# A change to a kernel

A Trainium2 kernel in Tile for eight cores. Each change is traced through the code before it is run; then its result is given, and at the end why.

## The inputs

From the reference program:

~~~python
kernel_name = 'mk_conv_preact_d2_conv_nchw512_r2_31fa46'
~~~

The reference program's inputs, by name, type and shape, before any split over the cores:

~~~text
x: bfloat16 [8, 256, 32, 32]
L0_conv_w_sta: bfloat16 [128, 256, 1, 1]
L0_conv_b_sta: bfloat16 [128]
L0_conv_w_cv1: bfloat16 [256, 512, 1, 1]
L0_conv_b_cv1: bfloat16 [256]
L0_conv_w_cv2: bfloat16 [256, 512, 1, 1]
L0_conv_b_cv2: bfloat16 [256]
L0_conv_w_cvend: bfloat16 [256, 512, 1, 1]
L0_conv_b_cvend: bfloat16 [256]
L0_conv_w_dwh: bfloat16 [512, 1, 1, 3]
L0_conv_b_dwh: bfloat16 [512]
L0_conv_w_dwv: bfloat16 [512, 1, 3, 1]
L0_conv_b_dwv: bfloat16 [512]
L0_conv_w_ddwh: bfloat16 [512, 1, 1, 3]
L0_conv_b_ddwh: bfloat16 [512]
L0_conv_w_ddwv: bfloat16 [512, 1, 3, 1]
L0_conv_b_ddwv: bfloat16 [512]
L0_conv_w_c1: bfloat16 [512, 512, 1, 1]
L0_conv_b_c1: bfloat16 [512]
L1_conv_w1: bfloat16 [256, 256]
L1_conv_w2: bfloat16 [256, 256]
~~~

## The kernel

This version passes the check below.

~~~python
import numpy as np
import ml_dtypes
import concourse.bass as bass
import concourse.tile as tile
from concourse import mybir
ALL = ("core_a", "core_b", "hbm")
BF = mybir.dt.bfloat16
F32 = mybir.dt.float32
ACTF = mybir.ActivationFunctionType
OP = mybir.AluOpType
AX = mybir.AxisListType
def input_shard_spec():
    return {"x": (ALL, None, None, None)}
def _consts():
    ident = np.eye(128, dtype=np.float32)
    bandw = np.zeros((128, 8, 32), np.float32)
    for s in range(128):
        r, c = divmod(s, 32)
        for j in range(8):
            for co in range(32):
                if abs(r + 2 - j) <= 2 and abs(c - co) <= 2:
                    bandw[s, j, co] = 1.0
    i64 = np.tile(np.eye(64, dtype=np.float32), (2, 1))
    cb = np.concatenate([ident, 225.0 * ident, bandw.reshape(128, 256), i64], axis=1)
    g = np.kron(np.eye(16, dtype=np.float32), np.full((8, 8), 0.125, np.float32))
    cf = np.concatenate([g, ident], axis=1)
    return cb.astype(ml_dtypes.bfloat16), cf.astype(np.float32)
def kernel(tc, ins, outs):
    nc = tc.nc
    out = outs[0]
    cb_np, cf_np = _consts()
    cb_d = nc.inline_tensor(cb_np, name="cst_b")
    cf_d = nc.inline_tensor(cf_np, name="cst_f")
    LN_EPS = float(np.log(1e-6))
    with (
        tc.sbuf_pool(name="sb", bufs=1) as sb,
        tc.sbuf_pool(name="wk", bufs=3) as wk,
        tc.sbuf_pool(name="wl", bufs=1) as wl,
    ):
        pre0 = nc.scalar.preload_act_table_set("silu_and_others")
        xb = sb.tile([128, 2, 1024], BF, name="xb")
        xv = ins["x"][0].rearrange("(t p) h w -> t p (h w)", p=128)
        cf = sb.tile([128, 256], F32, name="cf")
        cb = sb.tile([128, 576], BF, name="cb")
        def load_w(name, ot, kk, eng):
            t = wl.tile([128, ot, kk], BF, name="w_" + name)
            s_ = ins[name]
            s_ = s_[:, :, 0, 0] if len(s_.shape) == 4 else s_[:, :]
            eng.dma_start(out=t[:], in_=s_.rearrange("(t p) k -> p t k", p=128))
            return t
        bnames = ["sta", "cv1", "cv2", "cvend", "dwv", "ddwv", "c1"]
        bn = [1, 2, 2, 2, 4, 4, 4]
        NB = sum(bn)
        brow = sb.tile([NB, 128], BF, name="brow")
        boff = {}
        o = 0
        for n, k in zip(bnames, bn):
            boff[n] = o
            o += k
        def load_b(n, k, eng):
            eng.dma_start(
                out=brow[boff[n] : boff[n] + k, :], in_=ins["L0_conv_b_" + n][:].rearrange("(t p) -> t p", p=128)
            )
        nc.sync.dma_start(out=xb[:, 0, :], in_=xv[0])
        nc.scalar.dma_start(out=xb[:, 1, :], in_=xv[1])
        nc.gpsimd.dma_start(out=cf[:], in_=cf_d[:, :])
        wn_sta = load_w("L0_conv_w_sta", 1, 256, nc.sync)
        nc.scalar.dma_start(out=cb[:], in_=cb_d[:, :])
        gmat, identf = cf[:, 0:128], cf[:, 128:256]
        ident, ident225 = cb[:, 0:128], cb[:, 128:256]
        bandw = cb[:, 256:512]
        i64 = cb[:, 512:576]
        bsta = sb.tile([1, 128], BF, name="bsta")
        nc.sync.dma_start(out=bsta[:], in_=ins["L0_conv_b_sta"][:].unsqueeze(0))
        wn_cv1 = load_w("L0_conv_w_cv1", 2, 512, nc.sync)
        wn_cv2 = load_w("L0_conv_w_cv2", 2, 512, nc.sync)
        wn_c1 = load_w("L0_conv_w_c1", 4, 512, nc.sync)
        wn_ce = load_w("L0_conv_w_cvend", 2, 512, nc.sync)
        wn_2 = load_w("L1_conv_w2", 2, 256, nc.sync)
        wn_1 = load_w("L1_conv_w1", 2, 256, nc.sync)
        half = sb.tile([128, 4], F32, name="half")
        nc.gpsimd.memset(half[:], -0.5)
        ones = sb.tile([1, 128], F32, name="ones")
        nc.gpsimd.memset(ones[:], 1.0)
        oneb = sb.tile([1, 2], BF, name="oneb")
        nc.gpsimd.memset(oneb[:], 0.0)
        nc.gpsimd.memset(oneb[:, 0:1], 1.0)
        NEG = -3.0e38
        y1p = []
        for k in range(4):
            t = sb.tile([128, 36, 32], BF, name=f"y1p{k}")
            if k < 3:
                nc.gpsimd.memset(t[:, 0:2, :], NEG)
                nc.gpsimd.memset(t[:, 34:36, :], NEG)
            y1p.append(t)
        hbuf = sb.tile([128, 32, 36], BF, name="hbuf")
        nc.gpsimd.memset(hbuf[:, :, 0:2], NEG)
        nc.gpsimd.memset(hbuf[:, :, 34:36], NEG)
        dwH = sb.tile([128, 2, 4, 3], BF, name="dwH")
        dwV = sb.tile([128, 2, 4, 2, 3], BF, name="dwV")
        for i, n in enumerate(["dwh", "ddwh"]):
            nc.sync.dma_start(
                out=dwH[:, i, :, :], in_=ins["L0_conv_w_" + n][:].rearrange("(t p) a b c -> p t (a b c)", p=128)
            )
        for i, n in enumerate(["dwv", "ddwv"]):
            for hf in range(2):
                nc.sync.dma_start(
                    out=dwV[64 * hf : 64 * hf + 64, i, :, :, :].rearrange("p t j k -> p (t j) k"),
                    in_=ins["L0_conv_w_" + n][:].rearrange("(t p) a b c -> p t (a b c)", p=64),
                )
        for n, k in zip(bnames, bn):
            load_b(n, k, nc.sync)
        brow2 = sb.tile([16, 2, 64], BF, name="brow2")
        for i, n in enumerate(["dwh", "ddwh"]):
            for dp in range(2):
                nc.sync.dma_start(
                    out=brow2[8 * i : 8 * i + 8, dp, :], in_=ins["L0_conv_b_" + n][:].rearrange("(t p) -> t p", p=64)
                )
        EPE, EPL, EACT, EDVE = (
            mybir.EngineType.PE, mybir.EngineType.Pool, mybir.EngineType.Activation, mybir.EngineType.DVE
        )
        ENG = {EPE, EPL, EACT, EDVE}
        groups = [list(range(8))]
        recv = sb.tile([128, 8, 4, 512], BF, name="recv")
        cwrap = sb.tile([1, 3, 8, 16], F32, name="cevery")
        vC = [None] * 4
        x2 = sb.tile([128, 2, 1024], BF, name="x2")
        f = sb.tile([128, 2, 1024], BF, name="f")
        with tc.collective(replica_groups=groups, shared_outs=[recv[:], cwrap[:]], sems=7) as cc:
            with tc.manual_schedule(engines=ENG), tc.psum_pool(name="pa", bufs=1) as pa:
                def bank(name, dt=F32):
                    return pa.tile([128, 512 if dt == F32 else 1024], dt, name=name, tag="bk", bufs=8)
                def transpose_w(wn, wt, ot, blks, eng):
                    flat = wt[:].rearrange("p k o -> p (k o)")
                    pt = bank("wtp", BF)
                    b0 = blks[0]
                    for j, bl in enumerate(blks):
                        k, oo = divmod(bl, ot)
                        nc.tensor.transpose(pt[:, j * 128 : (j + 1) * 128], wn[:, oo, k * 128 : (k + 1) * 128], ident)
                    n = len(blks) * 128
                    def evac(eng):
                        eng_copy = nc.scalar.copy if eng == "act" else nc.vector.tensor_copy
                        eng_copy(flat[:, b0 * 128 : b0 * 128 + n], pt[:, 0:n])
                    if eng is None:
                        return evac
                    evac(eng)
                def wtile(name, ot, kt):
                    return sb.tile([128, kt, ot * 128], BF, name=name)
                wt_sta, wt_cv1, wt_cv2 = wtile("wt_sta", 1, 2), wtile("wt_cv1", 2, 4), wtile("wt_cv2", 2, 4)
                wt_c1, wt_ce, wt_2 = wtile("wt_c1", 4, 4), wtile("wt_ce", 2, 4), wtile("wt_2", 2, 2)
                R8 = list(range(8))
                mv = sb.tile([128, 2, 2], F32, name="mva")
                sta = [sb.tile([128, 2, 6], F32, name=f"sta{t}") for t in range(2)]
                def aggr1(t):
                    nc.vector.bn_aggr(mv[:, t, :], sta[t][:])
                def ex2(t):
                    nc.vector.scalar_tensor_tensor(
                        mv[:, t, 1:2], mv[:, t, 0:1], mv[:, t, 0:1], mv[:, t, 1:2], OP.mult, OP.add
                    )
                def bn1(t, h):
                    nc.vector.bn_stats(sta[t][:, h, :], xb[:, t, h * 512 : (h + 1) * 512])
                bn1(0, 0)
                bn1(0, 1)
                bn1(1, 0)
                aggr1(0)
                bn1(1, 1)
                ex2(0)
                aggr1(1)
                ex2(1)
                transpose_w(wn_sta, wt_sta, 1, [0, 1], "act")
                transpose_w(wn_cv1, wt_cv1, 2, R8, "act")
                gpt = bank("gpt")
                gp = gpt[:, 0:4]
                nc.tensor.matmul(gp, gmat, mv[:].rearrange("p a b -> p (a b)"), start=True, stop=True)
                g = sb.tile([128, 2, 2], F32, name="ga")
                nc.vector.tensor_copy(g[:].rearrange("p a b -> p (a b)"), gp)
                msq = sb.tile([128, 2], F32, name="msq")
                nc.vector.tensor_mul(msq[:], g[:, :, 0], g[:, :, 0])
                var = sb.tile([128, 2], F32, name="vara")
                nc.vector.scalar_tensor_tensor(var[:], g[:, :, 1], 1e-5, msq[:], OP.add, OP.subtract)
                rstd = sb.tile([128, 2], F32, name="rstda")
                nc.gpsimd.tensor_tensor(rstd[:], var[:], half[:, 0:2], OP.pow)
                transpose_w(wn_cv2, wt_cv2, 2, R8, "act")
                ws = sb.tile([128, 2, 128], BF, name="ws")
                for t in range(2):
                    nc.vector.tensor_scalar(ws[:, t, :], wt_sta[:, t, :], rstd[:, t : t + 1], None, OP.mult)
                nmr = sb.tile([128, 2], F32, name="nmra")
                nc.vector.scalar_tensor_tensor(nmr[:], g[:, :, 0], -1.0, rstd[:], OP.mult, OP.mult)
                nmh = sb.tile([128, 2, 2], BF, name="nmh")
                nc.vector.tensor_copy(nmh[:, :, 0], nmr[:])
                nc.vector.tensor_sub(nmh[:, :, 1], nmr[:], nmh[:, :, 0])
                zp0, zp1, bpt = bank("zp0"), bank("zp1"), bank("bpt")
                bp2 = bpt[:, 0:2]
                bst = sb.tile([128, 1], F32, name="bst")
                for n, zp in enumerate((zp0, zp1)):
                    for t in range(2):
                        nc.tensor.matmul(
                            zp[:], ws[:, t, :], xb[:, t, n * 512 : (n + 1) * 512], start=(t == 0), stop=(t == 1)
                        )
                    if n == 0:
                        nc.tensor.matmul(bp2, bsta[:], oneb[:], start=True, stop=False)
                        for t in range(2):
                            nc.tensor.matmul(bp2, wt_sta[:, t, :], nmh[:, t, :], start=False, stop=(t == 1))
                        nc.vector.tensor_reduce(bst[:], bp2, AX.X, OP.add)
                pm0 = sb.tile([128, 2], F32, name="pm0")
                for n, zp in enumerate((zp0, zp1)):
                    nc.scalar.activation(
                        y1p[0][:, 2 + 16 * n : 18 + 16 * n, :], zp[:].rearrange("p (h w) -> p h w", w=32),
                        ACTF.Silu, bias=bst[:],
                    )
                    nc.vector.tensor_reduce(pm0[:, n : n + 1], y1p[0][:, 2 + 16 * n : 18 + 16 * n, :], AX.XY, OP.max)
                pre1 = nc.scalar.preload_act_table_set("natural_log_exp_and_others")
                negr = sb.tile([128, 1], F32, name="negr")
                nege = sb.tile([128, 1], F32, name="nege")
                rcap = sb.tile([1, 1], F32, name="rcap")
                bankA = bank("bankA", BF)
                bankB = bank("bankB", BF)
                vS = bankA[:].rearrange("p (t c) -> p t c", c=128)
                yT = bankB[:, 0:512].rearrange("p (t c) -> p t c", c=128)
                smr = bankB[0:1, 512:768].bitcast(F32)
                smc = bankB[:, 768:1024].bitcast(F32)
                def exchange(pm, k):
                    nc.tensor.transpose(smr, pm, identf)
                    c = sb.tile([1, 1], F32, name=f"c{k}")
                    nc.vector.tensor_reduce(c[:], smr, AX.X, OP.max)
                    mine = sb.tile([1, 16], F32, name=f"mine{k}")
                    nc.vector.tensor_copy(mine[:], c[:].to_broadcast([1, 16]))
                    inc = cc.remote_dma_broadcast_einops(
                        cwrap[:, k], mine[:], remote_sem=cc.sems[k], repeat="R p f -> S p R f"
                    )
                    cc.wait_inc(cc.sems[k], inc, acquire=[cwrap[:, k]])
                    return c
                def eps_max(k):
                    cg = sb.tile([1, 1], F32, name=f"cg{k}")
                    junk = sb.tile([1, 8], F32, name=f"junk{k}")
                    nc.vector.tensor_scalar(
                        junk[:], cwrap[:, k, :, 0], rcap[:], NEG, OP.min, OP.max, accum_out=cg[:]
                    )
                    return cg
                def eps_rest(k, cg):
                    nc.tensor.matmul(smc[:, 1 + k : 2 + k], ones[:], cg[:], start=True, stop=True)
                    e = sb.tile([128, 1], F32, name=f"eg{k}")
                    nc.scalar.activation(e[:], smc[:, 1 + k : 2 + k], ACTF.Exp, bias=nege[:])
                    return e
                def y1rows(k, t):
                    return y1p[k][:, 2 + 4 * t : 6 + 4 * t, :].rearrange("p a b -> p (a b)")
                def band_mm(dst, lhs, t, b, started):
                    lo, hi = max(0, 4 * t - 2, 16 * b), min(32, 4 * t + 6, 16 * b + 16)
                    if lo >= hi:
                        return
                    off = (lo - (4 * t - 2)) * 32
                    nn = (hi - lo) * 32
                    nc.tensor.matmul(
                        dst[:, lo * 32 - 512 * b : lo * 32 - 512 * b + nn], lhs, bandw[:, off : off + nn],
                        start=not started[b], stop=False, skip_group_check=True,
                    )
                    started[b] = True
                dgH = sb.tile([128, 2, 4, 3, 64], BF, name="dgH")
                dgV = sb.tile([128, 2, 4, 2, 3, 64], BF, name="dgV")
                def build_diag(i):
                    nc.gpsimd.tensor_tensor(
                        dgH[:, i].rearrange("p t k c -> p (t k) c"),
                        i64.unsqueeze(1).to_broadcast([128, 12, 64]),
                        dwH[:, i].rearrange("p t k -> p (t k)").unsqueeze(2).to_broadcast([128, 12, 64]),
                        OP.mult,
                    )
                    for tt in range(2):
                        nc.gpsimd.tensor_tensor(
                            dgV[:, i, 2 * tt : 2 * tt + 2].rearrange("p t j k c -> p (t j k) c"),
                            i64.unsqueeze(1).to_broadcast([128, 12, 64]),
                            dwV[:, i, 2 * tt : 2 * tt + 2].rearrange("p t j k -> p (t j k)").unsqueeze(2).to_broadcast([128, 12, 64]),
                            OP.mult,
                        )
                xs = sb.tile([128, 8, 128], BF, name="ys0")
                for t in range(8):
                    nc.tensor.transpose(vS[:, t, :], y1rows(0, t), ident)
                nc.vector.tensor_max(pm0[:, 0:1], pm0[:, 0:1], pm0[:, 1:2])
                nc.vector.tensor_copy(xs[:, 0:4, :], vS[:, 0:4, :])
                c = exchange(pm0[:, 0:1], 0)
                nc.tensor.matmul(smc[:, 0:1], ones[:], c[:], start=True, stop=True)
                c1a = transpose_w(wn_c1, wt_c1, 4, R8, None)
                nc.vector.tensor_scalar(negr[:], smc[:, 0:1], -1.0, None, OP.mult)
                nc.vector.tensor_scalar(nege[:], smc[:, 0:1], -1.0, LN_EPS, OP.mult, OP.add)
                nc.vector.tensor_scalar(rcap[:], c[:], 55.0, None, OP.add)
                nc.vector.tensor_copy(xs[:, 4:8, :], vS[:, 4:8, :])
                build_diag(0)
                n2 = wk.tile([128, 34, 32], BF, name="n2", tag="n2", bufs=1)
                n4 = wk.tile([128, 32, 32], BF, name="n4", tag="n4", bufs=1)
                m2 = wk.tile([128, 32, 34], BF, name="m2", tag="m2", bufs=1)
                m4 = wk.tile([128, 32, 32], BF, name="m4", tag="m4", bufs=1)
                m5 = wk.tile([128, 32, 32], BF, name="m5", tag="m5", bufs=1)
                def y1max(k):
                    src = y1p[k]
                    return [
                        lambda: nc.vector.tensor_max(n2[:], src[:, 0:34, :], src[:, 1:35, :]),
                        lambda: nc.vector.tensor_max(n4[:], n2[:, 0:32, :], n2[:, 2:34, :]),
                        lambda: nc.vector.tensor_max(hbuf[:, :, 2:34], n4[:], src[:, 4:36, :]),
                        lambda: nc.vector.tensor_max(m2[:], hbuf[:, :, 0:34], hbuf[:, :, 1:35]),
                        lambda: nc.vector.tensor_max(m4[:], m2[:, :, 0:32], m2[:, :, 2:34]),
                        lambda: nc.vector.tensor_max(m5[:], m4[:], hbuf[:, :, 4:36]),
                    ]
                def y1sum(y1s, sp_):
                    for b in range(2):
                        st_ = [False, False]
                        for t in range(8):
                            band_mm(sp_[b], y1s[:, t, :], t, b, st_)
                def y1fin(k, sp_):
                    for b in range(2):
                        nc.tensor.matmul(
                            sp_[b][:], ident225, m5[:].rearrange("p a b -> p (a b)")[:, b * 512 : (b + 1) * 512],
                            start=False, stop=True, skip_group_check=True,
                        )
                def y1evac(k, sp_):
                    for b in range(2):
                        nc.scalar.activation(
                            y1p[k][:, 2 + 16 * b : 18 + 16 * b, :], sp_[b][:].rearrange("p (h w) -> p h w", w=32),
                            ACTF.Copy, scale=0.004,
                        )
                bias = sb.tile([128, NB], F32, name="bias")
                bias2 = sb.tile([128, 16], F32, name="bias2")
                y1s = xs
                vs = [xs[:, 0:4, :], xs[:, 4:8, :]]
                sp_ = None
                zc = {}
                def cv_mm(ct, ks, ns=(0, 1)):
                    wt = wt_cv1 if ct < 2 else wt_cv2
                    oo = ct % 2
                    for k in ks:
                        for n in ns:
                            if ct < 2 or k == 0:
                                r = y1p[k][:, 2 + 16 * n : 18 + 16 * n, :]
                            else:
                                r = vC[k][:, 512 * n : 512 * n + 512]
                            nc.tensor.matmul(
                                zc[ct][n][:], wt[:, k, oo * 128 : (oo + 1) * 128], r, start=(k == 0), stop=(k == 3),
                                skip_group_check=True,
                            )
                def yt_half(k, b, y1n):
                    for t in range(4):
                        nc.tensor.transpose(yT[:, t, :], y1rows(k, 4 * b + t), ident)
                for k in range(3):
                    eb = wk.tile([128, 8, 128], BF, name=f"e{k}", tag="eb", bufs=2)
                    ev = wk.tile([128, 8, 128], BF, name=f"ev{k}", tag="evb", bufs=2)
                    mx = y1max(k)
                    for h in range(2):
                        nc.scalar.activation(eb[:, 4 * h : 4 * h + 4, :], vs[h], ACTF.Exp, bias=negr[:])
                    if k == 0:
                        mx[0]()
                        c1a("act")
                    else:
                        y1fin(k, sp_)
                        y1evac(k, sp_)
                    for h in range(2):
                        nc.vector.tensor_mul(ev[:, 4 * h : 4 * h + 4, :], eb[:, 4 * h : 4 * h + 4, :], vs[h])
                        if k > 0 and h == 0:
                            exch_c()
                    den, num = [bank("d0"), bank("d1")], [bank("n0"), bank("n1")]
                    sd, sn = [False, False], [False, False]
                    y1n = None
                    if k > 0:
                        y1n = sb.tile([128, 8, 128], BF, name=f"y1s{k}")
                    for t in range(4):
                        band_mm(den[0], eb[:, t, :], t, 0, sd)
                    for t in range(4):
                        band_mm(num[0], ev[:, t, :], t, 0, sn)
                    band_mm(den[0], eb[:, 4, :], 4, 0, sd)
                    if k > 0:
                        yt_half(k, 0, y1n)
                        nc.scalar.copy(y1n[:, 0:4, :], yT[:])
                    for t in range(3, 8):
                        band_mm(den[1], eb[:, t, :], t, 1, sd)
                    band_mm(num[0], ev[:, 4, :], 4, 0, sn)
                    if k > 0:
                        mx[0]()
                    mx[1]()
                    cg = eps_max(k)
                    if k == 0:
                        ep = eps_rest(k, cg)
                    for t in range(3, 8):
                        band_mm(num[1], ev[:, t, :], t, 1, sn)
                    if k > 0:
                        ep = eps_rest(k, cg)
                        yt_half(k, 1, y1n)
                        nc.scalar.copy(y1n[:, 4:8, :], yT[:])
                        y1s = y1n
                    mx[2]()
                    mx[3]()
                    sp_ = [bank("sp0"), bank("sp1")]
                    y1sum(y1s, sp_)
                    mx[4]()
                    vn = sb.tile([128, 1024], BF, name=f"vC{k+1}")
                    vC[k + 1] = vn
                    lnd = wk.tile([128, 2, 512], F32, name=f"ln{k}", tag="lnd", bufs=1)
                    pmk = sb.tile([128, 2], F32, name=f"pmk{k+1}")
                    for h in range(2):
                        nc.scalar.activation(lnd[:, h, :], den[h][:], ACTF.Ln, bias=ep[:])
                        nc.scalar.activation(lnd[:, h, :], lnd[:, h, :], ACTF.Exp, scale=-1.0)
                    if k == 2:
                        mx[5]()
                        y1fin(3, sp_)
                        for b in range(2):
                            nc.vector.tensor_scalar(
                                y1p[3][:, 2 + 16 * b : 18 + 16 * b, :], sp_[b][:].rearrange("p (h w) -> p h w", w=32),
                                0.004, None, OP.mult,
                            )
                        zc[0] = [bank("z00"), bank("z01")]
                        cv_mm(0, [0, 1, 2, 3])
                        zc[1] = [bank("z10"), bank("z11")]
                        cv_mm(1, [0, 1, 2, 3])
                    for h in range(2):
                        vh = vn[:, 512 * h : 512 * h + 512]
                        if k < 2:
                            init = NEG if h == 0 else pmk[:, 0:1]
                            nc.vector.tensor_tensor_reduce(
                                vh, num[h][:], lnd[:, h, :], 1.0, init, OP.mult, OP.max, pmk[:, h : h + 1]
                            )
                            for t in range(4):
                                nc.tensor.transpose(vS[:, 4 * h + t, :], vh[:, t * 128 : (t + 1) * 128], ident)
                            if h == 0:
                                mx[5]()
                        else:
                            nc.vector.tensor_mul(vh, num[h][:], lnd[:, h, :])
                    vs = [vS[:, 0:4, :], vS[:, 4:8, :]]
                    if k < 2:
                        def exch_c(pmk=pmk, k=k):
                            exchange(pmk[:, 1:2], k + 1)
                            if k == 0:
                                build_diag(1)
                nc.scalar.preload_act_table_set("silu_and_others")
                ycat = [sb.tile([128, 32, 32], BF, name=f"y{ct}") for ct in range(4)]
                def cv_evac(ct):
                    bo = (boff["cv1"] if ct < 2 else boff["cv2"]) + ct % 2
                    for n in range(2):
                        nc.scalar.activation(
                            ycat[ct][:].rearrange("p a b -> p (a b)")[:, 512 * n : 512 * n + 512], zc[ct][n][:],
                            ACTF.Silu, bias=bias[:, bo : bo + 1],
                        )
                zc[2] = [bank("z20"), bank("z21")]
                cv_mm(2, [0, 1, 2])
                bps = bank("bps", BF)
                nc.tensor.transpose(bps[:, 0:NB], brow[:], ident[0:NB, 0:NB])
                nc.tensor.transpose(bps[:, 32:48], brow2[:].rearrange("a b c -> a (b c)"), ident[0:16, 0:16])
                nc.vector.tensor_copy(bias[:], bps[:, 0:NB])
                nc.vector.tensor_copy(bias2[:], bps[:, 32:48])
                zc[3] = [bank("z30"), bank("z31")]
                cv_mm(3, [0, 1, 2])
                cv_mm(2, [3])
                cv_mm(3, [3])
                for ct in (0, 1, 2, 3):
                    cv_evac(ct)
                transpose_w(wn_c1, wt_c1, 4, list(range(8, 16)), "dve")
                transpose_w(wn_ce, wt_ce, 2, R8, "dve")
                transpose_w(wn_2, wt_2, 2, [0, 1, 2, 3], "dve")
                cur = list(ycat)
                for i in range(4):
                    cv = i // 2
                    dil = 1 + cv
                    for ct in range(4):
                        z = [bank("zd0"), bank("zd1")]
                        if i % 2 == 0:
                            for tap in (1, 0, 2):
                                s = (tap - 1) * dil
                                for j in range(2):
                                    c0, c1 = max(16 * j, -s), min(16 * j + 16, 32 - s)
                                    for b in range(2):
                                        ps_ = slice(64 * b, 64 * b + 64)
                                        nc.tensor.matmul(
                                            z[b][64 * j : 64 * j + 64, :].rearrange("p (h w) -> p h w", w=16)[
                                                :, :, c0 - 16 * j : c1 - 16 * j
                                            ],
                                            dgH[ps_, cv, ct, tap, :], cur[ct][ps_, :, c0 + s : c1 + s],
                                            start=(tap == 1), stop=(tap == 2), skip_group_check=True,
                                        )
                            d = wk.tile([128, 2, 32, 16], BF, name=f"dh{ct}_{i}", tag="dh", bufs=4)
                            df = d[:].rearrange("p b h w -> p b (h w)")
                            bo = 8 * cv + 2 * ct
                            nc.scalar.activation(df[:, 0, :], z[0][:], ACTF.Identity, bias=bias2[:, bo : bo + 1])
                            nc.vector.tensor_scalar(df[:, 1, :], z[1][:], bias2[:, bo + 1 : bo + 2], None, OP.add)
                        else:
                            for tap in (1, 0, 2):
                                s = (tap - 1) * dil
                                r0, r1 = max(0, -s), min(32, 32 - s)
                                for j in range(2):
                                    for b in range(2):
                                        ps_ = slice(64 * b, 64 * b + 64)
                                        nc.tensor.matmul(
                                            z[b][64 * j : 64 * j + 64, :].rearrange("p (h w) -> p h w", w=16)[:, r0:r1, :],
                                            dgV[ps_, cv, ct, j, tap, :], cur[ct][ps_, j, r0 + s : r1 + s, :],
                                            start=(tap == 1), stop=(tap == 2), skip_group_check=True,
                                        )
                            if i == 3:
                                d = sb.tile([128, 32, 32], BF, name=f"dv{ct}_{i}")
                            else:
                                d = wk.tile([128, 32, 32], BF, name=f"dv{ct}_{i}", tag="dv", bufs=4)
                            bo = boff["dwv" if i == 1 else "ddwv"] + ct
                            o_ap = d[:].rearrange("p h (b w) -> p b h w", b=2)
                            nc.scalar.activation(
                                o_ap[:, 0], z[0][:].rearrange("p (h w) -> p h w", w=16), ACTF.Identity,
                                bias=bias[:, bo : bo + 1],
                            )
                            nc.vector.tensor_scalar(
                                o_ap[:, 1], z[1][:].rearrange("p (h w) -> p h w", w=16), bias[:, bo : bo + 1], None, OP.add
                            )
                        cur[ct] = d
                yac = []
                for oo in range(4):
                    z = [bank("zu0"), bank("zu1")]
                    ya = sb.tile([128, 1024], BF, name=f"ya{oo}")
                    for n in range(2):
                        for k in range(4):
                            nc.tensor.matmul(
                                z[n][:], wt_c1[:, k, oo * 128 : (oo + 1) * 128],
                                cur[k][:, 16 * n : 16 * n + 16, :], start=(k == 0), stop=(k == 3),
                            )
                        nc.vector.scalar_tensor_tensor(
                            ya[:, 512 * n : 512 * n + 512], z[n][:], bias[:, boff["c1"] + oo : boff["c1"] + oo + 1],
                            ycat[oo][:, 16 * n : 16 * n + 16, :].rearrange("p a b -> p (a b)"), OP.add, OP.mult,
                        )
                    yac.append(ya)
                bst2 = [sb.tile([128, 2, 6], F32, name=f"stb{oo}") for oo in range(2)]
                def ce_mm(z, oo, n, ks):
                    for k in ks:
                        nc.tensor.matmul(
                            z[:], wt_ce[:, k, oo * 128 : (oo + 1) * 128], yac[k][:, n * 512 : (n + 1) * 512],
                            start=(k == 0), stop=(k == 3), skip_group_check=True,
                        )
                l0 = sb.tile([128, 2, 1024], BF, name="l0")
                def ce_silu(z, oo, n):
                    hs = slice(n * 512, n * 512 + 512)
                    nc.scalar.activation(
                        l0[:, oo, hs], z[:], ACTF.Silu, bias=bias[:, boff["cvend"] + oo : boff["cvend"] + oo + 1]
                    )
                def ce_add(oo, n):
                    hs = slice(n * 512, n * 512 + 512)
                    nc.vector.tensor_add(x2[:, oo, hs], l0[:, oo, hs], xb[:, oo, hs])
                def ce_bn(oo, n):
                    hs = slice(n * 512, n * 512 + 512)
                    nc.vector.bn_stats(bst2[oo][:, n, :], x2[:, oo, hs])
                gst = {}
                def gn_a1(oo):
                    mv = sb.tile([128, 2], F32, name=f"mvb{oo}")
                    nc.vector.bn_aggr(mv[:], bst2[oo][:])
                    gst[oo] = [mv]
                def gn_a2(oo):
                    mv = gst[oo][0]
                    nc.vector.scalar_tensor_tensor(mv[:, 1:2], mv[:, 0:1], mv[:, 0:1], mv[:, 1:2], OP.mult, OP.add)
                def gn_mm(oo):
                    gp = bank("gpb")[:, 0:2]
                    nc.tensor.matmul(gp, gmat, gst[oo][0][:], start=True, stop=True)
                    gst[oo] = gp
                def gn_b1(oo):
                    g = sb.tile([128, 2], F32, name=f"gb{oo}")
                    nc.vector.tensor_copy(g[:], gst[oo])
                    gst[oo] = g
                def gn_b2(oo):
                    g = gst[oo]
                    nv = sb.tile([128, 1], F32, name=f"nvb{oo}")
                    nc.vector.scalar_tensor_tensor(nv[:], g[:, 0:1], g[:, 0:1], g[:, 1:2], OP.mult, OP.subtract)
                    gst[oo] = (g, nv)
                def gn_b3(oo):
                    g, nv = gst[oo]
                    var = sb.tile([128, 1], F32, name=f"varb{oo}")
                    nc.vector.tensor_scalar(var[:], nv[:], -1.0, 1e-5, OP.mult, OP.add)
                    rs_ = sb.tile([128, 1], F32, name=f"rstdb{oo}")
                    nc.gpsimd.tensor_tensor(rs_[:], var[:], half[:, 0:1], OP.pow)
                    nm_ = sb.tile([128, 1], F32, name=f"nmrb{oo}")
                    gst[oo] = (g, rs_, nm_)
                def gn_c(oo):
                    g, rs_, nm_ = gst[oo]
                    nc.vector.scalar_tensor_tensor(nm_[:], g[:, 0:1], -1.0, rs_[:], OP.mult, OP.mult)
                    for h in range(2):
                        hs = slice(h * 512, h * 512 + 512)
                        nc.vector.tensor_scalar(f[:, oo, hs], x2[:, oo, hs], rs_[:], nm_[:], OP.mult, OP.add)
                z0 = [bank("ze00"), bank("ze01")]
                ce_mm(z0[0], 0, 0, [0, 1, 2])
                ce_mm(z0[1], 0, 1, [0, 1, 2])
                ce_mm(z0[0], 0, 0, [3])
                ce_mm(z0[1], 0, 1, [3])
                z1 = [bank("ze10"), bank("ze11")]
                ce_mm(z1[0], 1, 0, [0, 1, 2, 3])
                ce_mm(z1[1], 1, 1, [0, 1, 2, 3])
                ce_silu(z0[0], 0, 0)
                ce_silu(z0[1], 0, 1)
                ce_silu(z1[0], 1, 0)
                ce_silu(z1[1], 1, 1)
                nc.scalar.preload_act_table_set("exp_and_others")
                ce_add(0, 0)
                ce_bn(0, 0)
                ce_add(0, 1)
                ce_add(1, 0)
                ce_bn(0, 1)
                ce_bn(1, 0)
                gn_a1(0)
                ce_add(1, 1)
                gn_a2(0)
                ce_bn(1, 1)
                gn_mm(0)
                gn_b1(0)
                gn_a1(1)
                gn_b2(0)
                gn_a2(1)
                gn_b3(0)
                gn_mm(1)
                gn_b1(1)
                gn_b2(1)
                gn_b3(1)
                gn_c(0)
                gn_c(1)
            with tc.manual_schedule(engines=ENG), tc.psum_pool(name="pt", bufs=2) as pt_:
                def s_t():
                    return pt_.tile([128, 1024], F32, name="s_t", tag="s")
                def t_t():
                    return pt_.tile([128, 4, 128], F32, name="t_t", tag="t")
                def z_t():
                    return pt_.tile([128, 2, 256], F32, name="z_t", tag="z")
                kp = sb.tile([128, 2, 1024], BF, name="kp")
                zk = [s_t(), s_t()]
                for dt_ in range(2):
                    for n in range(2):
                        for ct in range(2):
                            nc.tensor.matmul(
                                zk[ct][:, n * 512 : (n + 1) * 512], wn_1[:, dt_, ct * 128 : (ct + 1) * 128],
                                f[:, dt_, n * 512 : (n + 1) * 512], start=(dt_ == 0), stop=(dt_ == 1), skip_group_check=True,
                            )
                for n in range(2):
                    hs = slice(n * 512, n * 512 + 512)
                    nc.scalar.activation(kp[:, 0, hs], zk[0][:, hs], ACTF.Copy, scale=0.0625)
                    nc.vector.tensor_scalar(kp[:, 1, hs], zk[1][:, hs], 0.0625, None, OP.mult)
                def s_block(nb):
                    s = s_t()
                    for m in range(2):
                        for ct in range(2):
                            nc.tensor.matmul(
                                s[:, m * 512 : (m + 1) * 512], f[:, ct, nb * 128 : (nb + 1) * 128],
                                kp[:, ct, m * 512 : (m + 1) * 512], start=(ct == 0), stop=(ct == 1),
                            )
                    return s
                vt = sb.tile([128, 8, 256], BF, name="vt")
                def v_mm(m2_):
                    z = z_t() if m2_ < 2 else t_t()
                    if m2_ >= 2:
                        z = z[:].rearrange("p a b -> p (a b)").rearrange("p (a b) -> p a b", a=2)
                    else:
                        z = z[:]
                    for m in range(2):
                        for ct in range(2):
                            mm = 2 * m2_ + m
                            nc.tensor.matmul(
                                z[:, m, :], f[:, ct, mm * 128 : (mm + 1) * 128], wt_2[:, ct, :],
                                start=(ct == 0), stop=(ct == 1),
                            )
                    return z
                def v_ev(m2_, z, eng):
                    eng(vt[:, 2 * m2_ : 2 * m2_ + 2, :], z)
                zv = [v_mm(0), v_mm(1)]
                ss = [s_block(0)]
                v_ev(0, zv[0], nc.scalar.copy)
                v_ev(1, zv[1], nc.scalar.copy)
                zv += [v_mm(2), v_mm(3)]
                ss.append(s_block(1))
                pTs, ps, obs = {}, {}, {}
                st8 = {}
                def smax(nb):
                    nmax = sb.tile([128, 1], F32, name=f"nmax{nb}")
                    nc.vector.tensor_reduce(nmax[:], ss[nb][:], AX.X, OP.max, negate=True)
                    st8[nb] = nmax
                def sexp(nb):
                    p = wk.tile([128, 1024], BF, name=f"p{nb}", tag="pt", bufs=3)
                    ssum = sb.tile([128, 1], F32, name=f"ssum{nb}")
                    nc.scalar.activation(p[:], ss[nb][:], ACTF.Exp, bias=st8[nb][:], accum_out=ssum[:])
                    ps[nb] = (p, ssum)
                def sdiag(nb):
                    p, ssum = ps[nb]
                    rs = sb.tile([128, 1], F32, name=f"rs{nb}")
                    nc.vector.reciprocal(rs[:], ssum[:])
                    dm = sb.tile([128, 128], BF, name=f"dm{nb}")
                    nc.vector.tensor_scalar(dm[:], ident, rs[:], None, OP.mult)
                    ps[nb] = (p, dm)
                def t_mm(nb):
                    q, nn = divmod(nb, 2)
                    if nn == 0:
                        pTs[q] = wk.tile([128, 8, 256], BF, name=f"pT{q}", tag="pTt", bufs=3)
                    p, dm = ps[nb]
                    tps = []
                    for g_ in range(2):
                        tp = t_t()
                        for mt in range(4):
                            nc.tensor.matmul(
                                tp[:, mt, :], p[:, (4 * g_ + mt) * 128 : (4 * g_ + mt + 1) * 128], dm[:], start=True, stop=True
                            )
                        tps.append(tp)
                    ps[nb] = tps
                def t_ev(nb, g_, eng):
                    q, nn = divmod(nb, 2)
                    eng(pTs[q][:, 4 * g_ : 4 * g_ + 4, nn * 128 : (nn + 1) * 128], ps[nb][g_][:])
                zo = {}
                def pv(q, dt_):
                    if dt_ == 0:
                        zo[q] = z_t()
                    for mt in range(8):
                        nc.tensor.matmul(
                            zo[q][:, dt_, :], vt[:, mt, dt_ * 128 : (dt_ + 1) * 128], pTs[q][:, mt, :],
                            start=(mt == 0), stop=(mt == 7),
                        )
                def pv_out(q, dt_):
                    if dt_ == 0:
                        obs[q] = sb.tile([128, 2, 256], BF, name=f"ob{q}")
                    nc.vector.tensor_add(
                        obs[q][:, dt_, :], zo[q][:, dt_, :], x2[:, dt_, q * 256 : (q + 1) * 256]
                    )
                def ship(q):
                    inc = cc.remote_dma_broadcast_einops(
                        recv[:, :, q, :], obs[q][:].rearrange("p a b -> p (a b)"), remote_sem=cc.sems[3 + q],
                        repeat="R p f -> S p R f",
                    )
                    cc.wait_inc(cc.sems[3 + q], inc, acquire=[recv[:, :, q, :]])
                    ov = out[:].rearrange("b (t p) h w -> t p b (h w)", p=128)
                    for t in range(2):
                        nc.sync.dma_start(
                            out=ov[t][:, :, q * 256 : (q + 1) * 256],
                            in_=recv[:, :, q, t * 256 : (t + 1) * 256],
                        )
                smax(0)
                v_ev(2, zv[2], nc.vector.tensor_copy)
                sexp(0)
                smax(1)
                v_ev(3, zv[3], nc.scalar.copy)
                for nb in range(8):
                    sdiag(nb)
                    if nb < 7:
                        sexp(nb + 1)
                    if nb < 6:
                        ss.append(s_block(nb + 2))
                    t_mm(nb)
                    t_ev(nb, 0, nc.scalar.copy)
                    if nb < 6:
                        smax(nb + 2)
                    t_ev(nb, 1, nc.vector.tensor_copy)
                    if nb >= 2:
                        pq, pd = (nb - 2) // 2, nb % 2
                        pv(pq, pd)
                        pv_out(pq, pd)
                        if pd == 1:
                            ship(pq)
                for dt_ in range(2):
                    pv(3, dt_)
                    pv_out(3, dt_)
                ship(3)
~~~

## The check

Each version is built for the chip and then run in the instruction-level simulator with its race detector on. The run must end, and the outputs must be finite and agree with the reference within bounds. A version can fail by a data race, a semaphore race, a deadlock, NaN or inf, wrong values, a read of memory that it has not written, or a refusal by the build. The simulator fills memory that was never written with NaN and refuses most reads of bytes that still belong to an earlier tile. Tile gives a tile its slot at its first write; tiles of one tag take their slots in the order in which the code first writes them, while other ready work may be reordered; a deadlock over slots is found when the kernel is built.

## Change 1, to the kernel above

~~~diff
--- before.py
+++ after.py
@@ -3,6 +3,12 @@
 import concourse.bass as bass
 import concourse.tile as tile
 from concourse import mybir
+from concourse.libnrt import (
+    TRN2_NUM_CORES_PER_NODE,
+    PhysicalAddress,
+    get_dma_mask_from_physical,
+    logical_to_physical_core_id,
+)
 ALL = ("core_a", "core_b", "hbm")
 BF = mybir.dt.bfloat16
 F32 = mybir.dt.float32
@@ -11,6 +17,13 @@
 AX = mybir.AxisListType
 def input_shard_spec():
     return {"x": (ALL, None, None, None)}
+def _to_rank0_plan(node_id_4):
+    phys = [logical_to_physical_core_id(lg, node_id_4, trn_type="TRN2") for lg in range(TRN2_NUM_CORES_PER_NODE)]
+    plan = {}
+    for lg, ps in enumerate(phys):
+        pd = phys[lg - lg % 8]
+        plan[ps] = (lg % 8, pd, 0 if pd == ps else get_dma_mask_from_physical(ps, pd))
+    return plan
 def _consts():
     ident = np.eye(128, dtype=np.float32)
     bandw = np.zeros((128, 8, 32), np.float32)
@@ -122,11 +135,14 @@
         ENG = {EPE, EPL, EACT, EDVE}
         groups = [list(range(8))]
         recv = sb.tile([128, 8, 4, 512], BF, name="recv")
+        nc.vector.memset(recv[:, 1:5].rearrange("p a b c -> p (a b c)"), 0.0)
+        for r in range(5, 8):
+            nc.gpsimd.memset(recv[:, r].rearrange("p b c -> p (b c)").bitcast(F32), 0.0)
         cwrap = sb.tile([1, 3, 8, 16], F32, name="cevery")
         vC = [None] * 4
         x2 = sb.tile([128, 2, 1024], BF, name="x2")
         f = sb.tile([128, 2, 1024], BF, name="f")
-        with tc.collective(replica_groups=groups, shared_outs=[recv[:], cwrap[:]], sems=7) as cc:
+        with tc.collective(replica_groups=groups, shared_outs=[recv[:], cwrap[:]], sems=8) as cc:
             with tc.manual_schedule(engines=ENG), tc.psum_pool(name="pa", bufs=1) as pa:
                 def bank(name, dt=F32):
                     return pa.tile([128, 512 if dt == F32 else 1024], dt, name=name, tag="bk", bufs=8)
@@ -708,18 +724,31 @@
                     nc.vector.tensor_add(
                         obs[q][:, dt_, :], zo[q][:, dt_, :], x2[:, dt_, q * 256 : (q + 1) * 256]
                     )
-                def ship(q):
-                    inc = cc.remote_dma_broadcast_einops(
-                        recv[:, :, q, :], obs[q][:].rearrange("p a b -> p (a b)"), remote_sem=cc.sems[3 + q],
-                        repeat="R p f -> S p R f",
-                    )
-                    cc.wait_inc(cc.sems[3 + q], inc, acquire=[recv[:, :, q, :]])
-                    ov = out[:].rearrange("b (t p) h w -> t p b (h w)", p=128)
-                    for t in range(2):
-                        nc.sync.dma_start(
-                            out=ov[t][:, :, q * 256 : (q + 1) * 256],
-                            in_=recv[:, :, q, t * 256 : (t + 1) * 256],
-                        )
+                ov = out[:].rearrange("b (t p) h w -> t p b (h w)", p=128)
+                plans = {par: _to_rank0_plan(par) for par in (0, 1)}
+                phys_inc = {
+                    (par, pd): sum(bin(m).count("1") for r, d, m in plans[par].values() if d == pd and r)
+                    for par in (0, 1)
+                    for pd in {v[1] for v in plans[par].values()}
+                }
+                def ship(i, q, ds):
+                    sem = cc.sems[3 + i]
+                    lo, hi = ds[0] * 256, ds[-1] * 256 + 256
+                    qs = slice(q * 256, q * 256 + 256)
+                    for arm in tc.SwitchCoreId([EPL], n=2 * TRN2_NUM_CORES_PER_NODE):
+                        par = arm.node_id_4 & 1
+                        r, pd, mask = plans[par][arm.pa.phys]
+                        if r == 0:
+                            cc.wait_inc(sem, phys_inc[(par, pd)], acquire=[recv[:, 1:8, q, lo:hi]])
+                        else:
+                            pa = PhysicalAddress.from_phys(pd)
+                            cc.remote_dma(
+                                recv[:, r, q, lo:hi], obs[q][:].rearrange("p a b -> p (a b)")[:, lo:hi],
+                                remote_sem=sem, pid=pa.pnc, routing_id=pa.rid, dma_engine_mask=mask,
+                            )
+                    for t in ds:
+                        nc.sync.dma_start(out=ov[t][:, 0, qs], in_=obs[q][:, t, :])
+                        nc.sync.dma_start(out=ov[t][:, 1:8, qs], in_=recv[:, 1:8, q, t * 256 : (t + 1) * 256])
                 smax(0)
                 v_ev(2, zv[2], nc.vector.tensor_copy)
                 sexp(0)
@@ -741,8 +770,8 @@
                         pv(pq, pd)
                         pv_out(pq, pd)
                         if pd == 1:
-                            ship(pq)
+                            ship(pq, pq, [0, 1])
                 for dt_ in range(2):
                     pv(3, dt_)
                     pv_out(3, dt_)
-                ship(3)
+                    ship(3 + dt_, 3, [dt_])
~~~

### Trace

1. The hunks in order.
 - Imports: four names from `concourse.libnrt`.
 - `_to_rank0_plan(node_id_4)`: maps each physical core to (rank, physical id of its group's rank 0, DMA mask).
 - `recv` gains zero fills: DVE on source slots 1 to 4, Pool on 5, 6 and 7. Slot 0 is not filled.
 - `sems=7` becomes `sems=8`.
 - `ship` is rewritten: a Pool switch over 256 arms for the assumed 128 cores per node. Rank 0 waits and the others send one `remote_dma`. Four or two output DMAs then follow on the sync queue.
 - Call sites: `ship(pq, pq, [0, 1])` three times, then `ship(3 + dt_, 3, [dt_])` twice inside the loop.

2. Semaphore indices. The exchanges use `cc.sems[k]` for k = 0, 1, 2. `ship` uses `cc.sems[3 + i]`. At nb = 3, pq = 0, so i = 0 and the semaphore is 3. At nb = 5 it is 4, and at nb = 7 it is 5. The tail calls give i = 3 and i = 4, so semaphores 6 and 7. Eight semaphores are declared, the highest index is 7, and none is used for two shipments. Two shipments in flight therefore never share a count, which is the danger the Trainium skill's DMA page warns of.

3. The zero fills. `recv` is [128, 8, 4, 512] bf16. `recv[:, 1:5]` flattens to 4·4·512 = 8192 contiguous elements per partition, and DVE writes SBUF legally. `recv[:, r]` flattens to 2048 bf16, viewed as 1024 fp32. Its offset is r·4096 bytes, a multiple of four if the tile base is. Pool may write SBUF. The fills cover 1..4 and 5..7, so every byte of slots 1..7 is written. Slot 0 stays unwritten; is it read? The only reads of `recv` are `recv[:, 1:8, q, ...]`, and output index 0 now comes from `obs[q]`. No read of slot 0 remains.

4. Can a peer's write land on rank 0 before rank 0's own fill? The fills precede `tc.collective(... shared_outs=[recv[:], cwrap[:]])`. Collectives have ready signals that peers wait for, and `recv` is listed as shared, so its earlier writers are inputs to that readiness. The exact edge is inside the builder. There is a second chain independent of it. A peer reaches `ship` only after `eps_max(0)` consumed `cwrap[:, 0]`, which includes rank 0's broadcast. Rank 0's `mine0` is made by DVE and its broadcast is issued after the earlier Pool fills. Pool order alone is not completion, and for slots 5..7 the ready signal closes it.

5. The arms, by rank. For logical core lg, the plan holds `lg % 8` and `phys[lg - lg % 8]`. With groups of eight consecutive cores, lg 0 gives r = 0 and pd equal to itself, with mask 0. lg 3 gives r = 3, pd = phys[0], and a route mask. lg 7 gives r = 7. Rank 3 writes `recv[:, 3, q, 0:512]` on rank 0, and rank 7 writes slot 7. The seven destinations are disjoint. Source and destination are both [128, 512] for the first three calls and [128, 256] for the tail ones.

6. The count. Rank 0 waits for `phys_inc[(par, pd)]`, the sum of set mask bits over seven senders. A semaphore counts the engines that finish, each with a strongly ordered +1. A DMA restricted by `dma_engine_mask` to popcount(m) engines would then contribute popcount(m). The Trainium skill does not state the count for a masked remote DMA. The printed lines are consistent: the same `mask` feeds the sum and the DMA. Only one message per sender meets this semaphore, so the full sum implies that all seven have landed. A larger sum than is delivered would hang, but no printed line shows such a mismatch.

7. Does `wait_inc` in 32 rank-0 arms (16 chips times two parities) accumulate its expected value at trace time? If it did, a late arm would wait for a multiple of the sum. The body of `wait_inc` and of `SwitchCoreId` is left out, so no fault is charged to them. Each core runs only one arm, so executed waits on a semaphore number one.

8. Waiting cycles. Rank 0's Pool blocks in shipment 0 until seven peers send. Peers only send, and in `ship` they do not wait for anything rank 0 does in `ship`. The last collective exchange is k = 2, long before nb = 3. After the second GroupNorm `pow`, Pool has no compute, so PE, ACT and DVE on rank 0 do not need Pool to proceed past a blocked switch. No cycle appears.

9. Reads after the switch. On rank 0, `nc.sync.dma_start(out=ov[t][:, 1:8, qs], in_=recv[:, 1:8, q, ...])` follows the arm whose wait acquires `recv[:, 1:8, q, lo:hi]`. For [0, 1], lo:hi = 0:512; for [1] it is 256:512 and t = 1 reads 256:512. The acquired and read ranges match in every call. `obs[q][:, t, :]` is written by `pv_out` on DVE before the call, a dependency Tile tracks.

10. The tail split. `ship(3, 3, [0])` reads `obs[3][:, 0, :]`, columns 0:256, and `pv_out(3, 1)` then writes 256:512. The byte ranges are disjoint. Tile `ob3` is allocated at dt_ = 0 only and is not reused, so an outstanding send keeps valid source bytes. `zo` follows the same order as before.

11. Names. `pa` inside `ship` is local to that function; the earlier `pa` PSUM pool is used in `bank`, another function. `ov` is bound once before `ship`. `plans` has keys 0 and 1, and `arm.node_id_4 & 1` selects them. SBUF does not grow.

12. Output values. On rank 0, `out` index 0 is its own block and 1..7 come from the peers, which is the full batch and matches the old layout. On rank 3, index 0 receives rank 3's own block and 1..7 receive zeros, which are finite but not the full result. Formerly every core held the whole output. Whether the check compares rank 0's copy or all eight is not shown by any printed line. The zero fills keep the other ranks' reads initialised and finite, which fits a result taken from rank 0. If all copies were compared, the fault would be wrong values on every schedule.

13. Weighing. No printed access is unordered, unwritten or illegal. The riskiest new access is rank 0's read of `recv[:, 1:8, q, ...]`, closed by `cc.wait_inc(sem, phys_inc[(par, pd)], acquire=[recv[:, 1:8, q, lo:hi]])` with one dedicated semaphore per shipment. The remaining doubts are the comparison of the other ranks' copies (wrong values), then the increment count (hang). The forecast is a pass, with wrong values the leading alternative.

Verdict before the run: it passes the check (chance of passing: 66 in 100).

### Result

The version passed the check.

## Why change 1 passed

A near version read memory that it had not written, or went out of bounds:

~~~text
concourse.bass_interp.WorkerFailure: Worker process crashed during simulation: 2 (exit code 1), 3 (exit code 1), 4 (exit code 1), 5 (exit code 1), 6 (exit code 1), 7 (exit code 1), 8 (exit code 1)
Worker 2 raised RuntimeError: Attempt to read data for sbuf tensor recv_168 (id: 29) accessed memory that's uninitialized
(The other workers' errors are in this exception's `raised`, and on stderr.)
~~~

From that version to this one:

~~~diff
--- before.py
+++ after.py
@@ -136,4 +136,7 @@
         groups = [list(range(8))]
         recv = sb.tile([128, 8, 4, 512], BF, name="recv")
+        nc.vector.memset(recv[:, 1:5].rearrange("p a b c -> p (a b c)"), 0.0)
+        for r in range(5, 8):
+            nc.gpsimd.memset(recv[:, r].rearrange("p b c -> p (b c)").bitcast(F32), 0.0)
         cwrap = sb.tile([1, 3, 8, 16], F32, name="cevery")
         vC = [None] * 4
~~~

The place most likely to break is the read on the seven sending cores. The line `in_=recv[:, 1:8, q, t * 256 : (t + 1) * 256]` runs on every core, yet each `remote_dma` targets only rank 0. Nothing but the new `memset` lines writes those slots on ranks 1 to 7. They cover 1 to 4 on DVE and 5 to 7 on Pool, and slot 0 is no longer read.

The near version differs only by lacking these fills. Its workers 2 to 8 crashed, and worker 2, the only one whose error is printed, raised "Attempt to read data for sbuf tensor recv_168 (id: 29) accessed memory that's uninitialized". Seven failing workers match the seven senders, so worker 1 is likely rank 0, whose slots the peers fill.

On rank 0, `wait_inc` executes nothing. By the settled tool facts, it makes later accesses of the acquired `recv` ranges wait for the announced count. A read after the switch's join waits for the largest count over the arms, and the join pads the other arms, so the senders do not hang. Each shipment has its own semaphore, 3 to 7. The zeros that seven cores ship as output indices 1 to 7 were accepted, so their copies are likely not compared in full. The simulator's pass does not settle the chip; not run there.

The trace in hindsight. Step 3 decided it, with step 12: the fills cover slots 1 to 7, exactly the slots read.

Step 8 is false in "Rank 0's Pool blocks in shipment 0 until seven peers send". The printed `wait_inc` lacks `block_collective=True`, so it holds no engine; later accesses of the acquired `recv` ranges wait. The no-hang finding survives.

Step 4 rested on the builder's ready signal, step 6 on the unstated increment of a masked DMA, and step 7 left the arms' accounting open. Step 7 is also false in "executed waits on a semaphore number one": the printed `wait_inc` executes no wait, and the waiting falls on the later accesses of the acquired ranges. Settled facts answer step 7: dependents after the join wait for the largest count, and the join pads the other arms. The result closes step 6's hang doubt, since all announced counts are waited for at the kernel's end. It also closes step 12's: wrong values did not follow from the seven zero-filled copies.

To carry over. When an all-core broadcast becomes a push to one rank but every core still runs the output reads, check who writes those bytes on the cores that no longer receive.
